# A change to a kernel

A Trainium2 kernel in raw Bass. Each change is traced through the code before it is run; then its result is given, and at the end why.

## The inputs

From the reference program:

~~~python
kernel_name = 'mk_gnn_preln_d2_gnn_r32_1899d2'
~~~

The reference program's inputs, by name, type and shape:

~~~text
x: float32 [3125, 64]
src: int32 [103125]
dst: int32 [103125]
edge_weight: float32 [103125]
L0_gnn_W0: float32 [64, 64]
L0_gnn_b0: float32 [64]
L0_gnn_W1: float32 [64, 64]
L0_gnn_b1: float32 [64]
L1_gnn_W1: float32 [128, 128]
L1_gnn_b1: float32 [128]
L1_gnn_W2: float32 [128, 64]
L1_gnn_b2: float32 [64]
~~~

## The kernel

This version passes the check below. Parts that the changes do not touch are left out, as marked.

~~~python
import math
import concourse.bass as bass
from concourse import mybir
from contextlib import ExitStack
N = 3125
F = 64
HID = 128
E = 103125
PN = 125
NB = N // PN
TE = 128
GT = 17
GTP = GT + GT % 2
GE = GT * TE
NG = -(-E // GE)
PAIRS = (NG - 1) // 2
AHEAD = 2
TILES = (NG + AHEAD) * GT
NS = 128
FIELDS = 5
CB = 7
EB = 26
DB = EB // 2
TURNS = (NG - 1) // 2
CHUNKS = [range(b, min(b + CB, NB)) for b in range(0, NB, CB)]
W = 72
HW = W // 2
HR = 3 * HW
NV = -(-N // W)
NW = N + W
SECOND = 6
EARLY = 8
LOOPED = NG - EARLY - 2
PRIMED = 2
QUADS = [range(b, min(b + 4, NB)) for b in range(0, NB, 4)]
SPLIT = (0, 1, 2)
NSPLIT = 4 * len(SPLIT)
EIGHTS = [range(b, min(b + 8, NB)) for b in range(0, NB, 8)]
OWN = 4096.0
WHOLE = 12582912.0
assert OWN >= GE
MIN_NORM = 1e-15
MAXNORM = 1.0 - 0.004
ATANH_MAXNORM = math.atanh(MAXNORM)
ARENA = 30280
ARTANH = [1.0 / k for k in (13, 11, 9, 7, 5, 3)]
SMALL = 0.3
def gnn_kernel(nc, x, src_t, dst_t, w_t, w0T, b0, w1T, b1, W1, eb1, W2, eb2, out):
    f32, bf16, i32 = mybir.dt.float32, mybir.dt.bfloat16, mybir.dt.int32
    ALU = mybir.AluOpType
    ACT = mybir.ActivationFunctionType
    X = mybir.AxisListType.X
    ctx = ExitStack()
    with ctx:
        def sb(name, shape, dt=f32):
            return ctx.enter_context(nc.sbuf_tensor(name, shape, dt))
        def sem(name):
            return ctx.enter_context(nc.semaphore(name))
        xt_d = nc.dram_tensor("xt_table", (N, F), f32, kind="Internal").ap()
        p_d = nc.dram_tensor("p_table", (N, HID), f32, kind="Internal").ap()
        qf_d = nc.dram_tensor("q_full", (N, HID), f32, kind="Internal").ap()
        slot_d = nc.dram_tensor("slot_rows", (NG + AHEAD, 2 * EB * NS), bf16, kind="Internal").ap()
        a_d = nc.dram_tensor("adjacency", (NG, 128, NB * W), f32, kind="Internal").ap()
        q_d = nc.dram_tensor("q_table", (NW, 3 * HID), bf16, kind="Internal").ap()
# ... lines 65 to 68 left out
        A = sb("A", [PN, NB, F])
# ... lines 70 to 72 left out
        B = Bw[0:PN, :].rearrange("p (b f) -> p b f", b=NB)
        C = Cw[0:PN, :].rearrange("p (b f) -> p b f", b=NB)
        HT = HTw[0:F + 1, 0:NB * PN].rearrange("f (b p) -> f b p", b=NB)
        aggTw = sb("aggTw", [128, NW])
        RT = sb("RT", [HID, NW])
# ... lines 78 to 85 left out
        ZQ = sb("ZQ", [W, 3 * HID], bf16)
# ... lines 87 to 92 left out
        before = sb("before", [128, 128], bf16)
# ... lines 94 to 114 left out
        slot_dst = sb("slot_dst", [128, NG + AHEAD, NB, 2], bf16)
        slot_row = [sb(f"slot_row{k}", [2 * EB, NS], bf16) for k in range(2)]
        slots = [sb(f"slots{k}", [128, FIELDS, EB, 2], bf16) for k in range(2)]
        arena = sb("arena", [128, ARENA])
        at = [0]
        def carve(words, dt=f32, parts=128):
            at[0] += words
            assert at[0] <= ARENA, at[0]
            view = arena[0:parts, at[0] - words:at[0]]
            return view if dt == f32 else view.bitcast(dt)
        BK = [carve(GT * DB, bf16).rearrange("p (t b) -> p t b", b=EB) for _ in range(2)]
        S1 = [carve(GTP * NS // 2, bf16).rearrange("p (s t) -> p s t", t=GTP) for _ in range(2)]
        GF = [carve(GT * FIELDS * DB, bf16).rearrange("p (t f b) -> p t f b", f=FIELDS, b=EB)
              for _ in range(2)]
        OS = [carve(NB * 64, bf16).rearrange("p (b n) -> p b n", b=NB) for _ in range(2)]
        OD = carve(NB * HW, bf16).rearrange("p (b w) -> p b w", w=W)
        WD = [carve(3 * NB * HW, bf16).rearrange("p (c b w) -> p c b w", c=3, w=W) for _ in range(2)]
        AB = [carve(NB * W).rearrange("p (b w) -> p b w", w=W) for _ in range(2)]
# ... lines 133 to 135 left out
        ABS = [arena[:, i:i + NB * W].rearrange("p (b w) -> p b w", w=W) for i in starts[0:SECOND + EARLY]]
        OC = [Cw[:, i * GT * HW:(i + 1) * GT * HW].bitcast(bf16).rearrange("p (t w) -> p t w", w=W) for i in range(2)]
# ... lines 138 to 143 left out
        minus = carve(64, bf16)[0:1, :]
        third = [carve(NB) for _ in range(2)]
        at[0] = 0
        PQ = carve(NB * HID)[0:PN].rearrange("p (b h) -> p b h", h=HID)
        P3 = carve(NB * 3 * HID // 2, bf16, PN).rearrange("p (b c h) -> p b c h", c=3, h=HID)
        GP = [carve(GT * HID).rearrange("p (t h) -> p t h", h=HID) for _ in range(2)]
# ... lines 150 to 158 left out
        OB = [carve(NSPLIT * HW, bf16).rearrange("p (b w) -> p b w", w=W) for _ in range(2)]
        end = at[0]
        RQ = arena[0:PN, end:end + NB * HID].rearrange("p (b h) -> p b h", h=HID)
# ... lines 162 to 171 left out
        QF = carve(NB * HID, parts=PN).rearrange("p (b h) -> p b h", h=HID)
        RP = QF
        G = GP[0][:, 0:GTP // 2, :].rearrange("p t (a f) -> p (t a) f", a=2)[:, 0:GT, :]
        M = H0.rearrange("p t h -> p (t h)")[:, 0:GT * (F + 1)].rearrange("p (t f) -> p t f", t=GT)
# ... lines 176 to 179 left out
        PS = ctx.enter_context(nc.psum_tensor("PS", [128, 4096], f32))
        MU = PS[0:PN, 0:NB * F].rearrange("p (b f) -> p b f", b=NB)
        def bank(n):
            return PS[:, 512 * n:512 * n + 512]
        prefix_ps = bank(0)[:, 0:GT * EB].rearrange("p (t b) -> p t b", b=EB)
        slots_ps = bank(1)[:, 0:FIELDS * EB].rearrange("p (f b) -> p f b", b=EB)
        agg_ps = bank(2)[:, 0:W]
        row_t_ps = bank(3)[0:2 * EB, 0:NS]
        agg2_ps = [bank(4 + k)[:, 0:W] for k in range(2)]
        cnt_ps = [bank(2 + k)[:, 0:W] for k in range(2)]
        blocks_ps = [bank(4 + c)[:, 0:len(bs) * W].rearrange("p (b w) -> p b w", w=W)
                     for c, bs in enumerate(CHUNKS)]
        any_ps = bank(6)[:, 0:W]
        rs_ps = bank(7)[:, 0:W]
# ... lines 194 to 196 left out
        FOLDS = [(c, min(500, N - c)) for c in range(0, N, 500)]
# ... lines 198 to 213 left out
        square_asked, square_set = sem("square_asked"), sem("square_set")
        xt_set, xt_stored = sem("xt_set"), sem("xt_stored")
        p_ps, p_set, q_ps, q_set = sem("p_ps"), sem("p_set"), sem("q_ps"), sem("q_set")
        p_first, p_rest, p_second = sem("p_first"), sem("p_rest"), sem("p_second")
        q_first, q_read, q_second = sem("q_first"), sem("q_read"), sem("q_second")
        ht_quad = sem("ht_quad")
        p_stored, q3_set, q_stored = sem("p_stored"), sem("q3_set"), sem("q_stored")
        self_ps, self_set = sem("self_ps"), sem("self_set")
        squares_read = sem("squares_read")
        fin_ps, fin_set, out_stored = sem("fin_ps"), sem("fin_set"), sem("out_stored")
        q_tail = sem("q_tail")
        begun = sem("begun")
        loop_sems = []
        def counts(name, n=1):
            made = [sem(f"{name}{i}") for i in range(n)]
            loop_sems.extend(made)
            return made if n > 1 else made[0]
        def nth(i):
            return i + 1 + PRIMED
        primed = sem("primed")
        bucket_set, field_set, prefix_done, rank_set, slot1_set, slots_done, slots_set = (
            counts(n) for n in ("bucket_set", "field_set", "prefix_done", "rank_set", "slot1_set", "slots_done",
                                "slots_set"))
        dst1_set, onehots_set, third_set = counts("dst1_set"), counts("onehots_set"), counts("third_set")
        blocks_done, blocks_set = (counts(n, len(CHUNKS)) for n in ("blocks_done", "blocks_set"))
        applied, added = counts("applied"), counts("added")
        saved = counts("saved")
        a_stored = sem("a_stored")
        a_in = [sem(f"a_in{k}") for k in range(SECOND + EARLY)]
        applied2, added2, counted, cdloc_set, cone_set = (counts(n) for n in (
            "applied2", "added2", "counted", "cdloc_set", "cone_set"))
        rt_added = counts("rt_added")
        bc_in = sem("bc_in")
        qs_in = [sem(f"qs_in{k}") for k in range(2)]
        s_source_set, s_spread_set, s_onehot_set, s_t_done, s_relu_set, s_sum_done = (counts(n) for n in (
            "s_source_set", "s_spread_set", "s_onehot_set", "s_t_done", "s_relu_set", "s_sum_done"))
        s_rest_set, s_mid_set, s_low_set = (counts(n) for n in ("s_rest_set", "s_mid_set", "s_low_set"))
        row_done, row_set, row_saved = (counts(n) for n in ("row_done", "row_set", "row_saved"))
        row_stored, p3_set = sem("row_stored"), sem("p3_set")
        any_idx, any_gathered, any_gathered_q = ([sem(f"{n}{i}") for i in range(3)] for n in (
            "any_idx", "any_gathered", "any_gathered_q"))
        any_rows, any_dloc, any_onehot, any_sum, any_added, any_qidx = (
            [counts(f"{n}{i}_") for i in range(3)] for n in (
                "any_rows", "any_dloc", "any_onehot", "any_sum", "any_added", "any_qidx"))
        qf_stored, any_cleared = sem("qf_stored"), sem("any_cleared")
        block = ctx.enter_context(nc.Block())
        def groups(eng, body):
            body(0, 0, 0)
            with eng.Fori(0, PAIRS) as j:
                body(2 * j + 1, 1, j)
                body(2 * j + 2, 0, j + 1)
            if NG % 2 == 0:
                body(NG - 1, 1, PAIRS)
        def turns(eng, body):
            body(0, 0)
            body(1, 1)
            with eng.Fori(1, TURNS) as j:
                body(2 * j, 0)
                body(2 * j + 1, 1)
            for g in range(2 * TURNS, NG):
                body(g, g % 2)
        def split_slot(q):
            i = SPLIT.index(q)
            return i, slice(4 * i, 4 * i + 4)
        def from_second(g):
            return not (isinstance(g, int) and g == 0)
        def is_last(g):
            return isinstance(g, int) and g == NG - 1
        def from_third(g):
            return not (isinstance(g, int) and g < 2)
        def second_groups(eng, body):
            for g in range(SECOND):
                body(g, g, 0, g % 2)
            rounds = LOOPED // SECOND
            with eng.Fori(1, rounds) as j:
                for r in range(SECOND):
                    body(SECOND * j + r, r, j, r % 2)
# ... lines 291 to 296 left out
        def window(eng, group):
            return eng.value_load(tabi[0:1, bass.ds(group, 1)], min_val=0, max_val=N - 1)
        def in_order(eng, stage):
            eng.wait_ge(table_set if stage == 0 else ranks_checked, 1)
            return eng.value_load(oki[0:1, stage:stage + 1], min_val=0, max_val=1)
        @block.sync
        def _(sp):
            def by_sixteens(dest, source):
                return [(dest[ps], source[ps]) for ps in (slice(0, 112), slice(112, PN))]
# ... lines 306 to 321 left out
            def store_blocks(g, k, n):
                sp.wait_ge(blocks_set[-1], nth(g))
                sp.dma_start(a_d[bass.ds(g, 1), :, :].rearrange("g p w -> (g p) w"),
                             AB[k].rearrange("p b w -> p (b w)")).then_inc(a_stored, 16)
                store_rows(g + 1, 1 - k)
                sp.wait_ge(a_stored, 16 * (g + 1))
                sp.sem_inc(saved, 1)
                sp.wait_ge(row_stored, 16 * (g + 2))
                sp.sem_inc(row_saved, 1)
            def store_rows(g, k):
                sp.wait_ge(row_set, nth(g))
                last = slot_d[bass.ds(g, 1), :]
                sp.dma_start(last.rearrange("g (b s) -> (g b) s", s=NS), slot_row[k][:, :])\
                    .then_inc(row_stored, 16)
            def load_blocks(g, k):
                sp.dma_start(ABS[k].rearrange("p b w -> p (b w)"),
                             a_d[bass.ds(g, 1), :, :].rearrange("g p w -> (g p) w")).then_inc(a_in[k], 16)
            def load_second():
                for g in range(SECOND):
# ... lines 341 to 343 left out
                rounds = LOOPED // SECOND
                with sp.Fori(1, rounds) as j:
                    for r in range(SECOND):
                        sp.wait_ge(applied2, nth(SECOND * (j - 1) + r))
# ... lines 348 to 351 left out
            def any_indices(i):
                with sp.Fori(0, NG) as g:
                    sp.wait_ge(any_rows[i], nth(g - 1))
                    sp.dma_start(idx[0][:, :], src_t[:, bass.ds(g * GT, GT)]).then_inc(any_idx[i], 16)
            def store_table(l):
                sp.wait_ge(xt_set, l + 1)
                sp.dma_start(xt_d.rearrange("(p b) f -> p b f", b=NB), A[:, :, :]).then_inc(xt_stored, 16)
# ... lines 359 to 365 left out
            for l in range(2):
# ... lines 367 to 369 left out
                if l == 1:
                    with sp.If(fast == 1):
                        load_second()
            def load_sources(g):
                row = slot_d[bass.ds(g, 1), :].rearrange("g s -> (g s)")
                sp.wait_ge(s_source_set, nth(g - 1))
                sp.dma_start(src_bc, row[0:NB * NS].partition_broadcast(128)).then_inc(bc_in, 16)
            def load_destinations(g):
                row = slot_d[bass.ds(g, 1), :].rearrange("g s -> (g s)")
                sp.wait_ge(s_spread_set, nth(g - 1))
                sp.dma_start(dst_bc, row[EB * NS:(EB + NB) * NS].partition_broadcast(112)).then_inc(bc_in, 16)
            with sp.If(fast == 1):
                sp.wait_ge(squares_read, 1)
                load_sources(0)
                sp.wait_ge(norm_in, 2)
                load_destinations(0)
            with sp.If(fast == 0):
                sp.wait_ge(p_set, len(QUADS))
                for d, s in by_sixteens(p_d.rearrange("(p b) f -> p b f", b=NB), PQ):
# ... lines 389 to 394 left out
            def load_q(dest, base, done):
                for part in range(3):
                    sp.dma_start(dest[HW * part:HW * part + HW, :, :],
                                 q_d[bass.ds(base, W), HID * part:HID * part + HID]
                                 .rearrange("(a n) h -> n a h", a=2)).then_inc(done, 16)
            def load_window(g, k):
                if from_third(g):
                    sp.wait_ge(s_t_done, nth(len(QUADS) * (g - 1) - 1))
                load_q(qs[k], window(sp, g), qs_in[k])
            def load_next(g, k):
                if not is_last(g):
                    load_sources(g + 1)
                    load_destinations(g + 1)
                    load_window(g + 1, 1 - k)
            with sp.If(fast == 1):
                for c, bs in enumerate(QUADS):
                    sp.wait_ge(q3_set, c + 1)
# ... lines 412 to 427 left out
        def _(pool):
# ... lines 429 to 461 left out
            pool.tensor_tensor(u[0], u[0], u[2], ALU.subtract).then_inc(src_set, 1)
            pool.wait_ge(src_set, 1)
            pool.memset(rankT, 0.0).then_inc(consts_set, 1)
            pool.wait_ge(consts_set, 16)
            for s in loop_sems:
                pool.sem_inc(s, PRIMED)
            pool.sem_inc(primed, 1)
            pool.memset(aggTw[:, :], 0.0).then_inc(agg_cleared, 1)
            def any_gather(i, table, dest):
                with pool.Fori(0, NG) as g:
                    pool.wait_ge(any_idx[i], 16 * (g + 1))
                    pool.wait_ge(any_rows[i], nth(g - 1))
                    pool.sem_inc(begun, 1)
                    for t in range(GT):
                        pool.indirect_dma_start(dest[:, t, :], None, table[:, :],
                                                bass.IndirectOffsetOnAxis(ap=idx[0][:, t:t + 1], axis=0))\
                            .then_inc(any_gathered[i], 16)
                    if i == 2:
                        pool.wait_ge(any_qidx[i], nth(g))
                        pool.sem_inc(begun, 1)
                        for t in range(GT):
                            pool.indirect_dma_start(GP[1][:, t, :], None, qf_d[:, :],
                                                    bass.IndirectOffsetOnAxis(ap=idx[1][:, t:t + 1], axis=0))\
                                .then_inc(any_gathered_q[i], 16)
            fast = in_order(pool, 1)
            for l in range(2):
                if l == 1:
                    with pool.If(fast == 1):
                        pool.wait_ge(folded_ps, len(FOLDS))
                        pool.wait_ge(rows_ps, 1)
                        pool.memset(degree, 0.0).then_inc(agg_cleared, 1)
                        pool.memset(aggTw[:, :], 0.0).then_inc(agg_cleared, 1)
                with pool.If(fast == 0):
                    pool.wait_ge(xt_stored, 16 * (l + 1))
                    any_gather(l, xt_d, G)
            with pool.If(fast == 0):
                pool.wait_ge(p_stored, 32)
                pool.wait_ge(qf_stored, 16)
                any_gather(2, p_d, GP[0])
        @block.scalar
        def _(sc):
            done = {"asked": 0, "answers": 0, "squares": 0}
            def answer(fn):
                done["asked"] += 1
                done["answers"] += 1
                sc.wait_ge(asked, done["asked"])
                nc.scalar.activation(ans[0:PN, :], arg[0:PN, :], fn).then_inc(answered, 1)
            def answer_tanh():
                answer(ACT.Sqrt)
                sc.wait_ge(answered, done["answers"])
                done["answers"] += 1
                nc.scalar.activation(arg[0:PN, :], ans[0:PN, :], ACT.Tanh).then_inc(answered, 1)
            def square(dst, source):
                done["squares"] += 1
                sc.wait_ge(square_asked, done["squares"])
                nc.scalar.activation(dst, source, ACT.Square).then_inc(square_set, 1)
            def copy_ht(e):
                for c, bs in enumerate(QUADS):
                    sc.wait_ge(ht_ps, len(QUADS) * e + c + 1)
                    ps = bank(c)[0:F, 0:PN * len(bs)].rearrange("f (b p) -> f b p", p=PN)
                    nc.scalar.activation(HT[0:F, bs[0]:bs[-1] + 1, :], ps, ACT.Copy).then_inc(ht_quad, 1)
            def take_slots(g, k):
                sc.wait_ge(slots_done, nth(g))
                sc.wait_ge(onehots_set, nth(g - 2))
                nc.scalar.activation(slot_dst[:, bass.ds(g, 1), :, :].rearrange("p g b d -> p (g b) d"),
                                     slots_ps[:, 1, 0:NB].unsqueeze(2).broadcast_to([128, NB, 2]), ACT.Copy)
                nc.scalar.activation(third[k], slots_ps[:, 4, 0:NB], ACT.Copy)
                nc.scalar.activation(slots[k][:, :, :, :].rearrange("p f b d -> p (f b) d"),
                                     slots_ps.rearrange("p f b -> p (f b)").unsqueeze(2)
                                     .broadcast_to([128, FIELDS * EB, 2]), ACT.Copy).then_inc(slots_set, 1)
            def third_weights(g, k):
                sc.wait_ge(slots_set, nth(g))
                sc.wait_ge(dst1_set, nth(g))
                sc.wait_ge(blocks_done[-1], nth(g - 2))
                for bs in CHUNKS[1:]:
                    for b in bs:
                        last = nc.scalar.activation(WD[k][:, 2, b, :], OD[:, b, :], ACT.Copy, scale=third[k][:, b:b + 1])
                    last.then_inc(third_set, 1)
            def take_rows(g, k):
                sc.wait_ge(row_done, nth(g))
                sc.wait_ge(row_saved, nth(g - 2))
                nc.scalar.activation(slot_row[k][:, :], row_t_ps, ACT.Copy).then_inc(row_set, 1)
            def evict(g, k, n):
                third_weights(g, k)
                take_slots(g + 1, 1 - k)
                take_rows(g + 1, 1 - k)
                sc.wait_ge(saved, nth(g - 2))
                sc.wait_ge(applied, nth(g - 2))
                for c, bs in enumerate(CHUNKS):
                    sc.wait_ge(blocks_done[c], nth(g))
                    nc.scalar.activation(AB[k][:, bs[0]:bs[-1] + 1, :], blocks_ps[c], ACT.Copy)\
                        .then_inc(blocks_set[c], 1)
            def twice(table):
                return table.unsqueeze(2).broadcast_to([128, TILES, 2])
            sc.wait_ge(src_in, 16)
            nc.scalar.activation(u[0], srcI, ACT.Copy).then_inc(src_cast, 1)
            sc.wait_ge(dst_in, 16)
            nc.scalar.activation(dstT[:, :], dstI, ACT.Copy).then_inc(dst_set, 1)
            sc.wait_ge(w_in, 16)
            nc.scalar.activation(fieldT[:, :, 2, :], twice(wT[:, :]), ACT.Copy).then_inc(w_first, 1)
            answer(ACT.Sqrt)
            square(C[:, :, :], A[:, :, :])
            sc.wait_ge(consts_set, 15)
            copy_ht(0)
            sc.wait_ge(rest_set, 1)
            nc.scalar.activation(fieldT[:, :, 3, :], twice(u[3]), ACT.Copy).then_inc(w_second, 1)
            sc.wait_ge(src_set, 1)
            nc.scalar.activation(fieldT[:, :, 0, :], twice(u[1]), ACT.Copy).then_inc(fields_set, 1)
            sc.wait_ge(off_set, 1)
            nc.scalar.activation(fieldT[:, :, 1, :], twice(offT[:, :]), ACT.Copy, bias=1.0).then_inc(fields_set, 1)
            answer(ACT.Sqrt)
            answer_tanh()
            for l in range(2):
# ... lines 575 to 579 left out
                if l == 0:
                    sc.wait_ge(primed, 1)
                    fast = in_order(sc, 0)
                    with sc.If(fast == 1):
                        take_slots(0, 0)
                        take_rows(0, 0)
                        groups(sc, evict)
                    fast = in_order(sc, 1)
                if l == 0:
                    for i, (c, n) in enumerate(FOLDS):
# ... lines 590 to 599 left out
            def quad(table, c):
                return table[:, QUADS[c][0]:QUADS[c][-1] + 1]
            with sc.If(fast == 0):
                for c in range(len(QUADS)):
                    sc.wait_ge(q_ps, c + 1)
                    nc.scalar.activation(quad(QF, c), pq_ps[c], ACT.Copy).then_inc(q_set, 1)
                    sc.wait_ge(q_set, c + 1)
                    sc.sem_inc(q_read, 1)
                for c in range(len(QUADS)):
                    sc.wait_ge(p_ps, c + 1)
                    nc.scalar.activation(quad(PQ, c), pq_ps[c], ACT.Copy).then_inc(p_set, 1)
            with sc.If(fast == 1):
                for c in range(len(QUADS) + 1):
                    if c < len(QUADS):
                        sc.wait_ge(q_ps, c + 1)
                        nc.scalar.activation(quad(Q3, c)[:, :, 0, :], pq_ps[c], ACT.Copy).then_inc(q_first, 1)
                    if c:
                        sc.wait_ge(q_read, c)
                        nc.scalar.activation(quad(Q3, c - 1)[:, :, 1, :], quad(RQ, c - 1), ACT.Copy)\
                            .then_inc(q_second, 1)
                for c in range(len(QUADS) + 1):
                    if c < len(QUADS):
                        sc.wait_ge(p_ps, c + 1)
                        nc.scalar.activation(quad(PQ, c), pq_ps[c], ACT.Copy).then_inc(p_set, 1)
                        sc.wait_ge(p_set, c + 1)
                        nc.scalar.activation(quad(P3, c)[:, :, 0, :], quad(PQ, c), ACT.Copy).then_inc(p_first, 1)
                    if c:
                        sc.wait_ge(p_rest, c)
                        nc.scalar.activation(quad(P3, c - 1)[:, :, 1, :], quad(RP, c - 1), ACT.Copy)\
                            .then_inc(p_second, 1)
            sc.wait_ge(self_ps, 1)
# ... lines 631 to 636 left out
            def middle(g, k, q):
                i, at_b = split_slot(q)
                sc.wait_ge(s_rest_set, nth(len(SPLIT) * g + i))
                nc.scalar.activation(H3[k][:, at_b, 1, :], Hs[k][:, 4 * q:4 * q + 4, :], ACT.Copy).then_inc(s_mid_set, 1)
            def relu(g, k):
                sc.wait_ge(s_sum_done, nth(g - 2))
                for q, bs in enumerate(QUADS):
                    sc.wait_ge(s_t_done, nth(len(QUADS) * g + q))
                    whole = H3[k][:, split_slot(q)[1], 0, :] if q in SPLIT else Hs[k][:, bs[0]:bs[-1] + 1, :]
                    nc.scalar.activation(whole, ts_ps[q], ACT.Relu).then_inc(s_relu_set, 1)
                    if q - 1 in SPLIT:
                        middle(g, k, q - 1)
            with sc.If(fast == 1):
                sc.wait_ge(q_stored, 32 * len(QUADS))
                sc.wait_ge(p3_set, len(QUADS))
                turns(sc, relu)
        @block.vector
        def _(ve):
# ... lines 655 to 657 left out
            def link(ins):
                n_vec[0] += 1
                ins.then_inc(vec, 1)
                ve.wait_ge(vec, n_vec[0])
            def post(expr):
                n_ask[0] += 1
                expr.then_inc(asked, 1)
            def take():
                n_answer[0] += 1
                ve.wait_ge(answered, n_answer[0])
            def ask(expr):
                post(expr)
                take()
            def ask_square():
                n_square[0] += 1
                ve.sem_inc(square_asked, 1)
            def squares_ready():
                ve.wait_ge(square_set, n_square[0])
            P_ = slice(0, PN)
            def row(i):
                return rows[P_, i, :]
            a_, s_ = arg[P_, :], ans[P_, :]
            SS, S, NX, ATN, T, Q_, Z, T1, T2, T3, AC, BC = range(12)
            def tt(o, i, j, op):
                link(ve.tensor_tensor(o, i, j, op))
            def ts(o, i, c1, op1, c2=None, op2=ALU.bypass):
                link(ve.tensor_scalar(o, i, c1, c2, op1, op2))
            def clamp_scale(o, ss):
                ask(ve.tensor_scalar(a_, ss, MIN_NORM, None, ALU.max))
                link(ve.reciprocal(row(T1), s_))
                ts(o, row(T1), ATANH_MAXNORM, ALU.mult, 1.0, ALU.min)
            def tanh_scale(o, norm, ss):
                ask(ve.tensor_scalar(a_, ss, MIN_NORM, None, ALU.max))
                link(ve.reciprocal(row(T1), s_))
                take()
                ts(norm, a_, MAXNORM, ALU.min)
                tt(o, norm, row(T1), ALU.mult)
            def wide(r):
                return r.unsqueeze(2).broadcast_to([PN, NB, F])
            def layer_norm(dst, source):
                link(ve.tensor_reduce(row(T1), source, X, ALU.add))
                ts(row(T1), row(T1), 1.0 / F, ALU.mult)
                tt(dst, source, wide(row(T1)), ALU.subtract)
                tt(C[:, :, :], dst, dst, ALU.mult)
                link(ve.tensor_reduce(row(T2), C[:, :, :], X, ALU.add))
                ask(ve.tensor_scalar(a_, row(T2), 1.0 / F, 1e-5, ALU.mult, ALU.add))
                link(ve.reciprocal(row(T1), s_))
                link(ve.scalar_tensor_tensor(dst, dst, 0.0, wide(row(T1)), ALU.max, ALU.mult))
# ... lines 706 to 760 left out
            ve.tensor_copy(ramp1b[:, :], ramp[:, 1:1 + W])
            ve.tensor_copy(slot_of, rampb[:, 0:NS].unsqueeze(2).broadcast_to([128, NS, GTP]))
            ve.tensor_copy(colp[:, :], colpi[:, :])
            link(ve.tensor_copy(vtab[:, :], vtabi[:, :]))
# ... lines 765 to 773 left out
            def twice(table):
                return table.unsqueeze(2).broadcast_to([128, TILES, 2])
            ve.wait_ge(x_in, 32)
            layer_norm(A[:, :, :], x_sb[:, :, :])
# ... lines 778 to 786 left out
            ve.tensor_tensor(offT[:, :].rearrange("p (g t) -> p g t", t=GT),
                             dstT[:, :].rearrange("p (g t) -> p g t", t=GT),
                             basef[:, :].unsqueeze(2).broadcast_to([128, NG + AHEAD, GT]), ALU.subtract)\
                .then_inc(off_set, 1)
            ve.wait_ge(off_set, 1)
# ... lines 792 to 809 left out
            tanh_scale(row(T), row(NX), row(Q_))
            tt(yb[P_, :, :], yb[P_, :, :], rows[P_, T, 0:2].unsqueeze(2).broadcast_to([PN, 2, F]), ALU.mult)
            tt(ysq[P_, :, :], yb[P_, :, :], yb[P_, :, :], ALU.mult)
            link(ve.tensor_reduce(y2s[P_, :], ysq[P_, :, :], X, ALU.add))
            ve.wait_ge(primed, 1)
            ve.wait_ge(fields_set, 2)
            def pairs(ap, n):
                return ap.rearrange("p (n d) -> p n d", d=2).unsqueeze(1).broadcast_to([128, n, ap.shape[1] // 2, 2])
            def bucket_edges(g, k):
                ve.wait_ge(prefix_done, nth(g - 2))
                ve.wait_ge(field_set, nth(g - 2))
                nc.vector.tensor_tensor(BK[k].rearrange("p t (b d) -> p t b d", d=2), pairs(rampb[:, 0:EB], GT),
                                        bktT[:, bass.ds(g * GT, GT), :].unsqueeze(2).broadcast_to([128, GT, DB, 2]),
                                        ALU.is_equal).then_inc(bucket_set, 1)
            def edge_fields(g, k):
                ve.wait_ge(bucket_set, nth(g))
                ve.wait_ge(slots_done, nth(g - 2))
                shape = [128, GT, FIELDS, DB, 2]
                nc.vector.tensor_tensor(GF[k].rearrange("p t f (b d) -> p t f b d", d=2),
                                        BK[k].rearrange("p t (b d) -> p t b d", d=2).unsqueeze(2).broadcast_to(shape),
                                        fieldT[:, bass.ds(g * GT, GT), :, :].unsqueeze(3).broadcast_to(shape),
                                        ALU.mult).then_inc(field_set, 1)
            def rank_edges(g):
                ve.wait_ge(prefix_done, nth(g))
                with nc.allow_low_precision(reason="a rank below 256 is exact"):
                    nc.vector.tensor_reduce(rankT[:, bass.ds(g * GTP, GT)], prefix_ps, X, ALU.max).then_inc(rank_set, 1)
            def rank_onehots(g, k):
                ve.wait_ge(slots_done, nth(g - 2))
                ve.wait_ge(rank_set, nth(g))
                nc.vector.tensor_tensor(S1[k], slot_of,
                                        rankT[:, bass.ds(g * GTP, GTP)].unsqueeze(1).broadcast_to([128, NS, GTP]),
                                        ALU.is_equal).then_inc(slot1_set, 1)
            def slot_destinations(g, k):
                ve.wait_ge(slots_set, nth(g))
                ve.wait_ge(third_set, nth(3 * g - 1))
                nc.vector.tensor_tensor(OD.rearrange("p b (w d) -> p b w d", d=2), pairs(ramp1b[:, :], NB),
                                        slots[k][:, 1, 0:NB, :].unsqueeze(2).broadcast_to([128, NB, HW, 2]),
                                        ALU.is_equal).then_inc(dst1_set, 1)
            def slot_sources(g, k):
                ve.wait_ge(blocks_done[-1], nth(g - 2))
                nc.vector.tensor_tensor(OS[k].rearrange("p b (n d) -> p b n d", d=2), pairs(rampb[:, :], NB),
                                        slots[k][:, 0, 0:NB, :].unsqueeze(2).broadcast_to([128, NB, 64, 2]),
                                        ALU.is_equal)
            def slot_weights(g, k):
                ve.wait_ge(dst1_set, nth(g))
                for c, n in ((2, CB), (0, NB), (1, NB)):
                    last = nc.vector.tensor_tensor(
                        WD[k][:, c, 0:n].rearrange("p b (w d) -> p b w d", d=2),
                        OD[:, 0:n].rearrange("p b (w d) -> p b w d", d=2),
                        slots[k][:, 2 + c, 0:n, :].unsqueeze(2).broadcast_to([128, n, HW, 2]), ALU.mult)
                last.then_inc(onehots_set, 1)
            def add_sums(g):
                base = window(ve, g)
                ve.wait_ge(applied, nth(g))
                ve.wait_ge(added, nth(g - 1))
                win = aggTw[:, bass.ds(base, W)]
                nc.vector.tensor_tensor(win, win, agg_ps, ALU.add).then_inc(added, 1)
            def ask_ranks():
                ve.tensor_reduce(flag[:, 2:3], rankT, X, ALU.max).then_inc(ranks_max, 1)
                ve.wait_ge(ranks_max, 1)
                ve.tensor_scalar(flag[:, 3:4], flag[:, 2:3], float(NS - 1), None, ALU.is_le).then_inc(ranks_set, 1)
            def first_layer():
                def body(g, k):
                    rank_edges(g + 1)
                    bucket_edges(g + 2, k)
                    edge_fields(g + 1, 1 - k)
                    rank_onehots(g + 1, 1 - k)
                    slot_destinations(g, k)
                    slot_sources(g, k)
                    slot_weights(g, k)
                    if not (isinstance(g, int) and g < 2):
                        add_sums(g - 2)
# ... lines 882 to 886 left out
                for g in range(3):
                    body(g, g % 2)
                with ve.Fori(0, PAIRS - 1) as j:
                    body(2 * j + 3, 1)
                    body(2 * j + 4, 0)
# ... lines 892 to 900 left out
            def second_layer():
                def count_onehots(g, k):
                    ve.wait_ge(counted, nth(g - 2))
                    nc.vector.tensor_copy(offb[k], offT[:, bass.ds(g * GT, GT)].unsqueeze(2)
                                          .broadcast_to([128, GT, 2])).then_inc(cdloc_set, 1)
                    ve.wait_ge(cdloc_set, nth(g))
                    shape = [128, GT, HW, 2]
                    nc.vector.tensor_tensor(OC[k].rearrange("p t (w d) -> p t w d", d=2),
                                            rampb[:, 0:W].rearrange("p (w d) -> p w d", d=2).unsqueeze(1)
                                            .broadcast_to(shape),
                                            offb[k].unsqueeze(2).broadcast_to(shape),
                                            ALU.is_equal).then_inc(cone_set, 1)
                def body(g, at_k, n, k):
                    if not is_last(g):
                        count_onehots(g + 1, 1 - k)
                    base = window(ve, g)
                    ve.wait_ge(applied2, nth(g))
                    ve.wait_ge(added2, 2 * g + PRIMED)
                    win = aggTw[:, bass.ds(base, W)]
                    nc.vector.tensor_tensor(win, win, agg2_ps[k], ALU.add).then_inc(added2, 1)
                    ve.wait_ge(counted, nth(g))
                    win = degree[:, bass.ds(base, W)]
                    nc.vector.tensor_tensor(win, win, cnt_ps[k], ALU.add).then_inc(added2, 1)
                count_onehots(0, 0)
                second_groups(ve, body)
                ve.wait_ge(added2, 2 * NG + PRIMED)
            def any_order(i):
                dest = RT if i == 2 else aggTw[0:F, :]
                source = any_ps if i == 2 else any_ps[0:F, :]
                if i < 2:
# ... lines 931 to 937 left out
                    ve.wait_ge(any_cleared, 3 * (i + 1))
                with ve.Fori(0, NG) as g:
                    cols = bass.ds(g * GT, GT)
                    if i == 2:
                        ve.wait_ge(any_rows[i], nth(g - 1))
# ... lines 943 to 951 left out
                    else:
                        nc.vector.tensor_tensor(M[:, :, 0:F], G, wT[:, cols].unsqueeze(2)
                                                .broadcast_to([128, GT, F]), ALU.mult).then_inc(any_rows[i], 1)
                    with ve.Fori(0, NV) as v:
                        n = g * NV + v
                        ve.wait_ge(any_onehot[i], nth(n - 1))
                        nc.vector.tensor_scalar(dloc[0][:, :], dstT[:, cols], vtab[:, bass.ds(v, 1)], None,
                                                ALU.subtract).then_inc(any_dloc[i], 1)
                        ve.wait_ge(any_dloc[i], nth(n + (g + 1 if i == 2 else 0)))
# ... lines 961 to 967 left out
                        if i < 2:
                            win = degree[0:1, bass.ds(v * W, W)]
                            nc.vector.tensor_tensor(win, win, any_ps[F:F + 1, :], ALU.add)
                        win = dest[:, bass.ds(v * W, W)]
                        nc.vector.tensor_tensor(win, win, source, ALU.add).then_inc(any_added[i], 1)
                ve.wait_ge(any_added[i], nth(NG * NV - 1))
            def answer_ranks():
                ve.wait_ge(ranks_ps, 1)
                link(ve.tensor_scalar(flag[:, 4:5], ranks_flag_ps, 128.0, None, ALU.is_equal))
                link(ve.tensor_scalar(flag[:, 4:5], flag[:, 4:5], flag[:, 1:2], None, ALU.mult))
                ve.tensor_copy(oki[0:1, 1:2], flag[0:1, 4:5]).then_inc(ranks_checked, 1)
# ... lines 979 to 1023 left out
            def quad(table, c):
                return table[:, QUADS[c][0]:QUADS[c][-1] + 1]
            def source_onehots(g, k):
                ve.wait_ge(bc_in, 32 * (g + 1))
                if from_third(g):
                    ve.wait_ge(s_t_done, nth(len(QUADS) * (g - 1) - 1))
                nc.vector.tensor_scalar(OTs[k].rearrange("p b s -> p (b s)"), src_bc[0:PN, :], colp[0:PN, :], None,
                                        ALU.is_equal).then_inc(s_source_set, 1)
            def destination_onehots(k, a):
                return nc.vector.tensor_scalar(OTd[k][a].rearrange("p b s -> p (b s)"), dst_bc[0:HR, :],
                                               halfp[0:HR, 2 + a:3 + a], None, ALU.is_equal)
            def sum_onehots(g, k):
                ve.wait_ge(s_sum_done, nth(g - 2))
                dst = slot_dst[:, bass.ds(g, 1), :, :].rearrange("p g b d -> p (g b) d")
                pair, plain = [128, NSPLIT, HW, 2], [128, NB - NSPLIT, W]
                nc.vector.tensor_tensor(OB[k].rearrange("p b (w d) -> p b w d", d=2),
                                        ramp1b[:, :].rearrange("p (w d) -> p w d", d=2).unsqueeze(1).broadcast_to(pair),
                                        dst[:, 0:NSPLIT, :].unsqueeze(2).broadcast_to(pair), ALU.is_equal)
                nc.vector.tensor_tensor(Os[k], ramp[:, 1:1 + W].unsqueeze(1).broadcast_to(plain),
                                        dst[:, NSPLIT:NB, 0].unsqueeze(2).broadcast_to(plain),
                                        ALU.is_equal).then_inc(s_onehot_set, 1)
            def rest(g, k, q):
                i, at_b = split_slot(q)
                ve.wait_ge(s_relu_set, nth(len(QUADS) * g + q))
                nc.vector.scalar_tensor_tensor(Hs[k][:, 4 * q:4 * q + 4, :], ts_ps[q], 0.0, H3[k][:, at_b, 0, :],
                                               ALU.max, ALU.subtract).then_inc(s_rest_set, 1)
            def low(g, k, q):
                i, at_b = split_slot(q)
                ve.wait_ge(s_mid_set, nth(len(SPLIT) * g + i))
                nc.vector.tensor_tensor(H3[k][:, at_b, 2, :], Hs[k][:, 4 * q:4 * q + 4, :], H3[k][:, at_b, 1, :],
                                        ALU.subtract).then_inc(s_low_set, 1)
            with ve.If(fast == 1):
                source_onehots(0, 0)
                for a in range(2):
# ... lines 1058 to 1078 left out
                ve.wait_ge(q3_set, len(QUADS))
            with ve.If(fast == 0):
                ve.wait_ge(self_set, 1)
            def add_messages(g):
                base = window(ve, g)
                ve.wait_ge(s_sum_done, nth(g))
                ve.wait_ge(rt_added, nth(g - 1))
                win = RT[:, bass.ds(base, W)]
                nc.vector.tensor_tensor(win, win, rs_ps, ALU.add).then_inc(rt_added, 1)
            def add_step(g, k):
                ahead = not is_last(g)
                if from_third(g):
                    add_messages(g - 2)
                if ahead:
# ... lines 1093 to 1104 left out
                low(g, k, SPLIT[2])
            with ve.If(fast == 1):
                sum_onehots(0, 0)
                ve.wait_ge(self_set, 1)
# ... lines 1109 to 1111 left out
                ve.wait_ge(rt_added, nth(NG - 1))
            with ve.If(fast == 0):
                any_order(2)
            ve.sem_inc(fin_ps, 1)
# ... lines 1116 to 1121 left out
        def _(pe):
            mm = nc.tensor.matmul
            node_halves = (slice(0, F), slice(F, PN))
            def transposes():
                for c, bs in enumerate(QUADS):
                    for i, b in enumerate(bs):
                        last = nc.tensor.transpose(bank(c)[0:F, PN * i:PN * i + PN], A[:, b, :], ident[0:PN, 0:PN])
                    last.then_inc(ht_ps, 1)
            def product(weights, by_quad):
                for c, bs in enumerate(QUADS):
                    if by_quad:
                        pe.wait_ge(ht_quad, c + 1)
                    for b in bs:
                        for ps in node_halves:
                            last = mm(MU[ps, b, :], HT[0:F, b, ps], weights, start=True, stop=True)
                return last
# ... lines 1138 to 1144 left out
            product(w0_sb[:, :], True).then_inc(mu_ps, 1)
            pe.wait_ge(flag_set, 1)
            mm(PS[:, 3072:3073], ones[:, :], flag[:, 0:1], start=True, stop=True).then_inc(base_ps, 1)
            pe.wait_ge(primed, 1)
            def prefix(g, k):
                pe.wait_ge(bucket_set, nth(g))
                pe.wait_ge(rank_set, nth(g - 1))
                mm(prefix_ps, before[:, :], BK[k], start=True, stop=False)
                mm(prefix_ps, minus, onesb[0:1, 0:EB].unsqueeze(1).broadcast_to([1, GT, EB]), start=False, stop=False)
                for d in range(1, GT):
                    last = mm(prefix_ps[:, d:GT, :], onesb[:, :], BK[k][:, 0:GT - d, :], start=False,
                              stop=(d == GT - 1))
                last.then_inc(prefix_done, 1)
            def fill_slots(g, k):
                pe.wait_ge(slot1_set, nth(g))
                pe.wait_ge(field_set, nth(g))
                pe.wait_ge(slots_set, nth(g - 1))
                for t in range(GT):
                    last = mm(slots_ps, S1[k][:, :, t], GF[k][:, t, :, :], start=(t == 0), stop=(t == GT - 1))
                last.then_inc(slots_done, 1)
            def blocks(g, k):
                pe.wait_ge(onehots_set, nth(g))
                for c, bs in enumerate(CHUNKS):
                    pe.wait_ge(blocks_set[c], nth(g - 1))
                    if c:
                        pe.wait_ge(third_set, nth(3 * g + c - 1))
                    for i, b in enumerate(bs):
                        for part in range(3):
                            last = mm(blocks_ps[c][:, i, :], OS[k][:, b, :], WD[k][:, part, b, :],
                                      start=(part == 0), stop=(part == 2))
                    last.then_inc(blocks_done[c], 1)
            def slot_rows(g, k):
                pe.wait_ge(slots_set, nth(g))
                pe.wait_ge(row_set, nth(g - 1))
                mm(row_t_ps, slots[k][:, 0:2, :, 0].rearrange("p f b -> p (f b)"), identb[:, :], start=True, stop=True)\
                    .then_inc(row_done, 1)
            def apply(done, sums, adjacency):
                for b in range(NB):
                    half = slice(F * (b % 2), F * (b % 2) + F)
                    last = mm(sums[half, :], A[:, b, :], adjacency[0:PN, b, :], start=(b < 2), stop=(b >= NB - 2))
                last.then_inc(done, 1)
            def first_apply(g, k):
                pe.wait_ge(blocks_set[-1], nth(g))
                pe.wait_ge(added, nth(g - 1))
                apply(applied, agg_ps, AB[k])
            def sum_flags():
                pe.wait_ge(ranks_set, 1)
                mm(ranks_flag_ps, ones[:, :], flag[:, 3:4], start=True, stop=True).then_inc(ranks_ps, 1)
            def first_body(g, k, n):
                prefix(g + 2, k)
                fill_slots(g + 1, 1 - k)
                if not (isinstance(g, int) and g == 0):
                    first_apply(g - 1, 1 - k)
                slot_rows(g + 1, 1 - k)
                blocks(g, k)
            def second_body(g, at_k, n, k):
                if at_k is not None:
                    pe.wait_ge(a_in[at_k], 16 * (n + 1))
                if from_third(g):
                    pe.wait_ge(added2, 2 * g - 3 + PRIMED)
                apply(applied2, agg2_ps[k], AB[k] if at_k is None else ABS[at_k])
                pe.wait_ge(cone_set, nth(g))
                if from_third(g):
                    pe.wait_ge(added2, 2 * g - 2 + PRIMED)
                for t in range(GT):
# ... lines 1210 to 1212 left out
            def any_order(i):
                with pe.Fori(0, NG) as g:
                    with pe.Fori(0, NV) as v:
                        n = g * NV + v
                        pe.wait_ge(any_rows[i], nth(g))
                        pe.wait_ge(any_onehot[i], nth(n))
                        pe.wait_ge(any_added[i], nth(n - 1))
                        for t in range(GT):
                            last = mm(any_ps if i == 2 else any_ps[0:F + 1, :],
                                      H0[:, t, :] if i == 2 else M[:, t, :], O0[:, t, :],
                                      start=(t == 0), stop=(t == GT - 1))
                        last.then_inc(any_sum[i], 1)
            for l in range(2):
                if l == 0:
                    fast = in_order(pe, 0)
                    with pe.If(fast == 1):
                        prefix(0, 0)
                        prefix(1, 1)
# ... lines 1231 to 1236 left out
                        pe.wait_ge(row_set, nth(NG))
                    with pe.If(fast == 0):
                        sum_flags()
                    fast = in_order(pe, 1)
                else:
                    with pe.If(fast == 1):
                        pe.wait_ge(xt_set, 2)
                        second_groups(pe, second_body)
                with pe.If(fast == 0):
                    any_order(l)
                blocks = aggTw[:, 0:N].rearrange("f (p b) -> f b p", b=NB)
# ... lines 1248 to 1318 left out
            def sum_step(g, k):
                if not is_last(g):
                    spread(g + 1, 1 - k)
                sum_messages(g, k)
# ... lines 1323 to 1335 left out
def kernel(**inputs):
# ... lines 1337 to 1339 left out
    def tiles(a, fill):
        flat = np.concatenate([np.asarray(a), np.full(TILES * TE - E, fill, np.asarray(a).dtype)])
        return np.ascontiguousarray(flat.reshape(TILES, TE).T)
# ... lines 1343 to 1352 left out
    for name, a in given:
        a = np.ascontiguousarray(a)
        arrays[f"in_{name}"] = a
        args.append(nc.dram_tensor(f"in_{name}", a.shape, mybir.dt.from_np(a.dtype), kind="ExternalInput").ap())
    args.append(nc.dram_tensor("out", (N, F), mybir.dt.float32, kind="ExternalOutput").ap())
# ... lines 1358 to 1361 left out
~~~

## The check

Each version is built for the chip and then run in the instruction-level simulator with its race detector on. The run must end, and the outputs must be finite and agree with the reference within bounds. A version can fail by a data race, a semaphore race, a deadlock, NaN or inf, wrong values, a read of memory that it has not written, or a refusal by the build. The simulator fills memory that was never written with NaN and refuses most reads of bytes that still belong to an earlier tile. The race detector takes semaphore waits and drains, with what follows from them, as order. Queue order serves between TensorE's matmuls and transposes, except in the row-tile case below; on another engine it does not order a compute instruction's write after an earlier compute instruction's read, whatever the distance. It also counts as data races, when nothing orders them, two engines on one PSUM bank and 32-partition quadrant, reads included; two matmuls from different row tiles of one tiling mode into one bank and quadrant; and two Pool instructions in which different Q7 cores both read or both write the same 16 partitions, the cores being counted from each operand's start partition. A wait on an engine's compute instruction covers its earlier compute instructions. Most reads of SBUF or PSUM bytes last written under another tensor's name are refused, padding included.

## Change 1, to the kernel above

~~~diff
--- before.py
+++ after.py
@@ -235,6 +235,7 @@
             counts(n) for n in ("bucket_set", "field_set", "prefix_done", "rank_set", "slot1_set", "slots_done",
                                 "slots_set"))
         dst1_set, onehots_set, third_set = counts("dst1_set"), counts("onehots_set"), counts("third_set")
+        copied = counts("copied")
         blocks_done, blocks_set = (counts(n, len(CHUNKS)) for n in ("blocks_done", "blocks_set"))
         applied, added = counts("applied"), counts("added")
         saved = counts("saved")
@@ -483,6 +484,21 @@
                             pool.indirect_dma_start(GP[1][:, t, :], None, qf_d[:, :],
                                                     bass.IndirectOffsetOnAxis(ap=idx[1][:, t:t + 1], axis=0))\
                                 .then_inc(any_gathered_q[i], 16)
+            def copy_slots(g, k):
+                pool.wait_ge(slots_set, nth(g))
+                if from_third(g):
+                    pool.wait_ge(third_set, nth(len(CHUNKS) * (g - 2) + len(CHUNKS) - 1))
+                nc.gpsimd.tensor_copy(slot_dst[:, bass.ds(g, 1), :, :].rearrange("p g b d -> p (g b) d"),
+                                      slots[k][:, 1, 0:NB, :])
+                nc.gpsimd.tensor_copy(third[k], slots[k][:, 4, 0:NB, 0]).then_inc(copied, 1)
+            fast = in_order(pool, 0)
+            with pool.If(fast == 1):
+                copy_slots(0, 0)
+                copy_slots(1, 1)
+                with pool.Fori(1, NG // 2) as j:
+                    copy_slots(2 * j, 0)
+                    copy_slots(2 * j + 1, 1)
+                copy_slots(NG, 0)
             fast = in_order(pool, 1)
             for l in range(2):
                 if l == 1:
@@ -523,17 +539,15 @@
             def take_slots(g, k):
                 sc.wait_ge(slots_done, nth(g))
                 sc.wait_ge(onehots_set, nth(g - 2))
-                nc.scalar.activation(slot_dst[:, bass.ds(g, 1), :, :].rearrange("p g b d -> p (g b) d"),
-                                     slots_ps[:, 1, 0:NB].unsqueeze(2).broadcast_to([128, NB, 2]), ACT.Copy)
-                nc.scalar.activation(third[k], slots_ps[:, 4, 0:NB], ACT.Copy)
+                sc.wait_ge(copied, nth(g - 2))
                 nc.scalar.activation(slots[k][:, :, :, :].rearrange("p f b d -> p (f b) d"),
                                      slots_ps.rearrange("p f b -> p (f b)").unsqueeze(2)
                                      .broadcast_to([128, FIELDS * EB, 2]), ACT.Copy).then_inc(slots_set, 1)
             def third_weights(g, k):
-                sc.wait_ge(slots_set, nth(g))
+                sc.wait_ge(copied, nth(g))
                 sc.wait_ge(dst1_set, nth(g))
                 sc.wait_ge(blocks_done[-1], nth(g - 2))
-                for bs in CHUNKS[1:]:
+                for bs in CHUNKS:
                     for b in bs:
                         last = nc.scalar.activation(WD[k][:, 2, b, :], OD[:, b, :], ACT.Copy, scale=third[k][:, b:b + 1])
                     last.then_inc(third_set, 1)
@@ -841,7 +855,7 @@
                                         ALU.is_equal).then_inc(slot1_set, 1)
             def slot_destinations(g, k):
                 ve.wait_ge(slots_set, nth(g))
-                ve.wait_ge(third_set, nth(3 * g - 1))
+                ve.wait_ge(third_set, nth(len(CHUNKS) * g - 1))
                 nc.vector.tensor_tensor(OD.rearrange("p b (w d) -> p b w d", d=2), pairs(ramp1b[:, :], NB),
                                         slots[k][:, 1, 0:NB, :].unsqueeze(2).broadcast_to([128, NB, HW, 2]),
                                         ALU.is_equal).then_inc(dst1_set, 1)
@@ -852,7 +866,7 @@
                                         ALU.is_equal)
             def slot_weights(g, k):
                 ve.wait_ge(dst1_set, nth(g))
-                for c, n in ((2, CB), (0, NB), (1, NB)):
+                for c, n in ((0, NB), (1, NB)):
                     last = nc.vector.tensor_tensor(
                         WD[k][:, c, 0:n].rearrange("p b (w d) -> p b w d", d=2),
                         OD[:, 0:n].rearrange("p b (w d) -> p b w d", d=2),
@@ -1166,8 +1180,7 @@
                 pe.wait_ge(onehots_set, nth(g))
                 for c, bs in enumerate(CHUNKS):
                     pe.wait_ge(blocks_set[c], nth(g - 1))
-                    if c:
-                        pe.wait_ge(third_set, nth(3 * g + c - 1))
+                    pe.wait_ge(third_set, nth(len(CHUNKS) * g + c))
                     for i, b in enumerate(bs):
                         for part in range(3):
                             last = mm(blocks_ps[c][:, i, :], OS[k][:, b, :], WD[k][:, part, b, :],
~~~

### Trace

1. The hunks in order.
   - `copied = counts("copied")`: one more primed loop semaphore.
   - Pool gains `copy_slots`, run for groups 0 to `NG` under stage-0 `fast`. It reads `slots[k]`, writes `slot_dst` and `third[k]`, waits on `slots_set` and `third_set`, and increments `copied`.
   - `take_slots` loses two activations out of `slots_ps` and gains a wait on `copied`.
   - `third_weights` waits on `copied` instead of `slots_set`, and covers all of `CHUNKS`.
   - `slot_destinations` changes the factor on `third_set` from 3 to `len(CHUNKS)`.
   - `slot_weights` drops plane 2 of chunk 0.
   - PE `blocks` waits on `third_set` for every chunk, chunk 0 included.

2. Constants. `NB` = 25, `GE` = 2176 and `NG` = 48. `CHUNKS` has lengths 7, 7, 7 and 4, so `len(CHUNKS)` = 4. `nth(i)` = i + 3. The old code had 3 increments of `third_set` per group; the new one has 4. The primed value is 2.

3. Does the `third_set` arithmetic agree at all three waiters?
   - `slot_destinations(0)` needs nth(-1) = 2, which priming gives. `slot_destinations(1)` needs nth(3) = 6 = 2 + 4, all of group 0. Group 47 needs nth(187) = 190 = 2 + 188, all of groups 0 to 46.
   - PE chunk c of group g needs 4g + c + 3. For g = 0, c = 0 that is 3, the first chunk; for g = 47, c = 3 it is 194, the last increment.
   - Pool at g = 2 needs nth(3) = 6; at g = 48 it needs nth(187) = 190, the end of group 46.
   Each value is reached by scalar increments alone after priming, so the counts match.

4. Trips of Pool. There are calls for 0 and 1; `Fori(1, 24)` gives j = 1 to 23, so g = 2 to 47; then 48. That is 49 calls. Scalar runs `take_slots(0, 0)` and `take_slots(g + 1, 1 - k)` for g = 0 to 47, so 0 to 48, also 49. Parities agree: even groups use k = 0, and 48 uses 0. `slot_dst` has 50 group rows, so index 48 is in bounds.

5. Is `copied` primed before use? `counts` appends it while the program is traced, before Pool's `for s in loop_sems`. Scalar waits `primed` before `take_slots(0, 0)`. There `copied` nth(-2) = 1 and, for g = 1, 2 are met by priming. At g = 2 the wait is for 3, which only `copy_slots(0)` supplies. At g = 48 it is 49, that is `copy_slots(46)`. Only Pool increments `copied` and only scalar increments the two counts Pool waits on, after `primed`. No second source can meet a wait.

6. Are the new operands legal? Pool reads `slots[k][:, 1, 0:NB, :]`, bf16 [128, 25, 2] in SBUF, into a bf16 view of the same shape. The second copy reads [128, 25] with step 2 and writes fp32 `third[k]`. Neither touches PSUM, which the Trainium skill's PSUM page forbids to GpSimd; that is why the source moved to `slots`. Both start at partition 0, so each core keeps its own 16 partitions.

7. Does the move from fp32 PSUM to bf16 lose bits in `third`? The field tables are multiplied by one-hot `BK` into `GF`, declared bf16, and `S1` selects a rank slot, so each valid slot sums one bf16 value with zeros. Casting that to bf16 is exact. The old chunk 0 already used `slots[k][:, 4, ...]` from bf16. Values are unchanged.

8. Overwrite of `slots[k]` while Pool reads it? `take_slots(g)` now waits `copied` nth(g-2), and the increment sits on Pool's second copy, covering the first. VE's readers remain behind `onehots_set` nth(g-2), and PE's `slot_rows(g-2)` precedes `fill_slots(g)`, whose `slots_done` is waited on. Closed.

9. Overwrite of `third[k]` while scalar reads it? For g = 2, Pool waits 6, the last increment of `third_weights(0, 0)`. For g = 3 it waits nth(7) = 10, the end of group 1. In the read direction, `third_weights(g)` waits `copied` nth(g). Closed both ways.

10. `slots_ps`, bank 1: the one remaining activation reads it and carries `slots_set`, which `fill_slots(g+1)` waits on. The removed activations had no waits of their own.

11. `WD[k][:, 2, 0:7]` is now written by scalar. Scalar waits `blocks_done[-1]` nth(g-2), after PE's reads of that buffer; PE chunk 0 waits nth(4g). Planes 0 and 1 are still behind `onehots_set`. The planes do not overlap.

12. `OD`: scalar's reads end before `slot_destinations(g+1)`, through nth(4g+3). VE's own reads in `slot_weights(g)` also precede that write. Is there a wait on VE between? `rank_onehots(g+2)` waits `rank_set` nth(g+2), incremented by `rank_edges(g+2)`, issued after `slot_weights(g)`; the wait covers the earlier instructions. Closed in the printed body.

13. A cycle? `third_weights(g)` needs `copied(g)`, which needs `slots_set(g)` from `evict(g-1)` and `third_set` of g-2, both earlier on scalar. It needs `dst1_set(g)`, which needs `third_set` of g-1, earlier too, and `blocks_done[-1]` of g-2. PE `blocks(g)` needs `third_set` of g only. PE `slot_rows(g+1)` needs `take_slots(g+1)`, after `third_weights(g)`, whose inputs do not depend on PE's later work. Every edge goes back to an earlier group or stage. Pool's new `in_order(pool, 0)` waits `table_set`, as PE and scalar do before the layer.

14. Who reads `slot_dst`? `sum_onehots(g)` on VE, for groups up to 47. `copied(47)` reaches scalar in `third_weights(47)`, whose chunks PE consumes in `blocks(47)`. Later VE work follows through the folds and products. Closed for 0 to 47; row 48 has no printed reader.

15. The tail: who waits on `copied` for group 48? Nobody. `take_slots(48)` waits for 46 and `third_weights(47)` for 47. So Pool's last write of `third[0]` is ordered with later users of the arena only through Pool's own later signals. `third` is carved in the arena, which is reused. In the fast path Pool later issues `memset(degree, 0.0)` with `agg_cleared`, covering the copy for whoever waits on it.

16. Could something write `third[0]`'s bytes before that signal? The candidates are the `ABS` loads in `load_second`. The carves up to `AB` sum to 442 + 2304 + 2210 + 3200 + 900 + 5400 + 3600 = 18056 words. Eight blocks of 1800 fit below `AB` (which begins at 14456), and six above it end at 28856, leaving 1424 words. `third` may lie in that remainder or under a block. The lines with `starts`, the carves before `minus` and the first loads of `load_second` are left out, so an overlap is not shown. The question stays open as a risk.

17. Weighing. The counts, the two-deep buffers, PSUM and the values close on printed lines. The riskiest new access is Pool's write of `third[k]`, closed in the loop by `pool.wait_ge(third_set, ...)` and `sc.wait_ge(copied, nth(g))`. The only remaining fault would be a data race of the group-48 write with an arena reload, which the printed lines do not establish. The forecast is a pass with real doubt.

Verdict before the run: it passes the check (chance of passing: 62 in 100).

### Result

The version failed with a data race.

~~~text
RaceCondition: Single-core race (core 0)
WRITE(arena) without proper synchronization with prior op WRITE(arena) which is Pool instruction #125, but this WRITE is only synchronized with Pool instructions through #123. The current op is SDMA packets on HWDGE queue of SP (qSPDynamicHW) engines 0,1,2,3,4,5,6,7,8,9,10,11,12,13,14,15 (#123 on engine 0).
Prior Instruction I-763 :  PL TensorCopy out=[dt.float32@arena_set+24822:[[30280, 128], [1, 25]]] in=[dt.bfloat16@slots0_set+208:[[260, 128], [2, 25]]]  update:S[copied0]++1
Current Instruction I-226 :  SP DMACopy out=[dt.float32@arena_set+23456:[[30280, 128], [1, 1800]]] in=[dt.float32@adjacency_set+9907200:[[1800, 128], [1, 1800]]] queue=qSPDynamicHW mode=Copy oob_is_err=True cce_op=AluOpType.bypass single_packet=False ant_dge_precooked=True  update:S[a_in11]+=16
~~~

## Trying a fix

Steps 15 and 16 name it: Pool #125 is the `third[0]` copy of `copy_slots(NG, 0)`, word 24822; SP's `a_in11` load of group 43 covers 23456 to 25255, with Pool covered through #123. Nothing printed reads group 48's two outputs, so removing the call beats adding a wait.

~~~diff
--- before.py
+++ after.py
@@ -499,5 +499,4 @@
                     copy_slots(2 * j, 0)
                     copy_slots(2 * j + 1, 1)
-                copy_slots(NG, 0)
             fast = in_order(pool, 1)
             for l in range(2):
~~~

Pool's last copy is then group 47's, which `third_weights(47)` waits for before the blocks that SP stores. The highest wait on `copied` is `nth(47)` = 50, and Pool still supplies it: 2 primed plus 48. `take_slots(48)` needs only `nth(46)`. The risk is a left-out reader of row 48 of `slot_dst`, which would now be unwritten, or a later race that this one hid. Both look unlikely. Chance of passing: 87 in 100.

The patched version passed the check.

The run confirms that the call for group 48 made the race and that no left-out line needs row 48 of `slot_dst` on the path that was run; the patched version was not run on a chip. The patch cures the fault and gives up only those copies. With the call kept, a scalar wait for `copied` `nth(g + 1)` in `evict`, after `take_slots(g + 1, 1 - k)` and ahead of `blocks_set`, is another place to mend, untested. The forecast guessed about left-out readers and said so.

## Why change 1 failed

The rule comes from the check's text: a wait on an engine's compute instruction covers its earlier compute instructions. Another engine's write is covered only where a chain of waits leads to it. `take_slots(48)` waits for `copied` nth(46) = 49, and `third_weights(47)` for nth(47) = 50. No printed wait asks for 51.

Before the change, scalar wrote `third[k]` in `take_slots(48)`, ahead of its `blocks_set` increments, so SP's wait in `store_blocks` covered it.

A chip could be harmed. The Trainium skill's overview says that engines synchronize only through semaphores, so a late Pool write would overwrite 25 adjacency words per partition. How likely that timing is was not run.

The trace in hindsight. Step 15 found the fault: "Who waits on `copied` for group 48? Nobody." It then leaned on `memset(degree, 0.0)` with `agg_cleared`, without a printed wait by SP on that semaphore before the loads.

Step 9's "Closed both ways" speaks of scalar's reads of `third[k]` and holds; it says nothing of what later writes those bytes.

Step 16's sums are right: 14 blocks of 1800 take 25200 of the 26680 words outside `AB`. That left little room for `third`, carved after `AB`, to escape. Its own layout puts block 11 at 18056 + 5400 = 23456.

Step 17 then treated the overlap as unestablished. It never asked what had ordered the old write: `take_slots(g + 1, 1 - k)` stands before the `blocks_set` increments in `evict`, which cover scalar's writes but not Pool's group-48 copy. No step made that comparison.

To carry over. When a write moves to another engine, find for every trip, the last included, the wait that used to cover it, and check that it still does or that another one does. A prefetched tail group with no consumer can still write into memory that is reused afterwards.
